# A change to a kernel

A Trainium2 kernel in raw Bass. Each change is traced through the code before it is run; then its result is given, and at the end why.

## The inputs

From the reference program:

~~~python
kernel_name = 'mk_hybrid_d1_jaxref_r8_66f085'
~~~

The reference program's inputs, by name, type and shape:

~~~text
L0_attn_a_Q: float32 [8, 1024, 128]
L0_attn_a_rot_w: float32 [3, 128]
L0_attn_a_scale: float32 [1]
L0_attn_a_bias: float32 []
L0_attn_b_W_in: float32 [772, 128]
L0_attn_b_conv_w: float32 [512, 4]
L0_attn_b_conv_b: float32 [512]
L0_attn_b_dt_bias: float32 [4]
L0_attn_b_A_log: float32 [4]
L0_attn_b_D: float32 [4]
L0_attn_b_norm_w: float32 [256]
L0_attn_b_W_out: float32 [128, 256]
L0_ffn_gate_w: float32 [128, 8]
L0_ffn_gate_b: float32 [8]
L0_ffn_sw1: float32 [1, 128, 256]
L0_ffn_sb1: float32 [1, 256]
L0_ffn_sw2: float32 [1, 128, 128]
L0_ffn_sb2: float32 [1, 128]
L0_ffn_rw1: float32 [8, 128, 256]
L0_ffn_rb1: float32 [8, 256]
L0_ffn_rw2: float32 [8, 128, 128]
L0_ffn_rb2: float32 [8, 128]
~~~

## The kernel

This version passes the check below. Parts that the changes do not touch are left out, as marked.

~~~python
import concourse.bass as bass
from concourse import mybir
from contextlib import ExitStack
N_W = 15
N_TPC = 8
N_DVE = 12
SPN = 15
def hybrid_block_kernel(nc: bass.Bass, Q: bass.AP, rot_w: bass.AP, scale: bass.AP, bias: bass.AP,
                        W_in: bass.AP, conv_w: bass.AP, conv_b: bass.AP, dt_bias: bass.AP, A_log: bass.AP,
                        D_skip: bass.AP, norm_w: bass.AP, W_out: bass.AP, gate_w: bass.AP, gate_b: bass.AP,
                        sw1: bass.AP, sb1: bass.AP, sw2: bass.AP, sb2: bass.AP, rw1: bass.AP, rb1: bass.AP,
                        rw2: bass.AP, rb2: bass.AP, masks: bass.AP, out: bass.AP):
# ... lines 13 to 18 left out
    T = S // P
# ... lines 20 to 36 left out
    with ctx:
# ... lines 38 to 45 left out
        ident, swap, upto, after = (mk[:, n, :] for n in range(4))
# ... lines 47 to 123 left out
        HT = T // 2
# ... lines 125 to 172 left out
        names = """ld_x ld_w ld_m ld_s su_w su_bc su_bcs su_rot su_mf su_m su_tap su_tp su_tpc su_dve su_fin su_n2
# ... lines 174 to 176 left out
            m_cv m_pz m_zc m_U m_L m_lx m_bt m_xb m_G m_gm m_mt m_xdt m_xw m_hc m_in m_ie m_y1 m_y2 m_y4 m_sq m_ms
# ... lines 178 to 185 left out
        def reached(eng, sm, value):
            if not (isinstance(value, int) and value <= 0):
# ... lines 188 to 217 left out
        def _(pool):
# ... lines 219 to 260 left out
                    pool.wait_ge(s["f_xa%d" % k], g * NA + j + 1)
                    if j > 1:
                        pool.wait_ge(s["f_as%d" % k], g * (NA - 1) + j - 1)
                    pool.tensor_tensor(wsum[:, par, 0, :], wsum[:, par, 0, :], wsum[:, par, j, :],
                                       ALU.add).then_inc(s["f_as%d" % k], 1)
                def group(g, par, late, last):
                    if not last:
                        rows_lo(g + 1, 1 - par)
                    for j in range(1, NA - 1):
                        sum_weighed(g, par, j)
                    if not late:
                        power(g + 2)
                    sum_weighed(g, par, NA - 1)
                power(0)
                rows_lo(0, 0)
                power(1)
                group(0, 0, False, False)
                group(1, 1, False, False)
                with pool.Fori(1, NG // 2 - 1) as i:
                    group(2 * i, 0, False, False)
                    group(2 * i + 1, 1, False, False)
                group(NG - 2, 0, True, False)
                group(NG - 1, 1, True, True)
            experts(0)
            def rows_power_half(b, hf):
                h = slice(hf * HT, (hf + 1) * HT)
                pool.wait_ge(s["m_ve"], b * 2 + hf + 1)
                pool.tensor_tensor(rstd[:, h], ve[:, h], half[:, 0:HT], ALU.pow).then_inc(s["m_rs"], 1)
            def steps_of_a(b, hf, c):
                q = b * 2 + hf
                pool.wait_ge(s["m_al"], q + 1)
                reached(pool, s["m_L"], q * HT + c - 1)
                up = upto.unsqueeze(1).broadcast_to([P, H, P])
                pool.tensor_tensor(Uh[:, c % 2], up, fp(ahr[:, hf, c, :]).unsqueeze(2).broadcast_to([P, H, P]),
                                   ALU.mult).then_inc(s["m_U"], 1)
                pool.tensor_tensor(Ul[:, c % 2], up, fp(alr[:, hf, c, :]).unsqueeze(2).broadcast_to([P, H, P]),
                                   ALU.mult).then_inc(s["m_U"], 1)
            def root(n, t):
                pool.wait_ge(s["m_ms"], n + 1)
                pool.tensor_tensor(yrs[:, t:t + 1], yms[:, t:t + 1], half[:, 0:1], ALU.pow).then_inc(s["m_rr"], 1)
            def sequence(b, first, last):
                for t in range(T):
                    hf, c = divmod(t, HT)
                    q, n = b * 2 + hf, b * T + t
                    x4 = xb[:, c % 2, 0:DI].rearrange("p (h e) -> p h e", h=H)
                    pool.wait_ge(s["m_xb"], n + 1)
                    reached(pool, s["m_ie"], n - 1)
                    pool.tensor_tensor(xdt[:, c % 2], x4, dtv[:, hf, c, :].unsqueeze(2).broadcast_to([P, H, HD]),
                                       ALU.mult).then_inc(s["m_xdt"], 1)
                    pool.wait_ge(s["m_dec"], q + 1)
                    pool.wait_ge(s["m_xdt"], n + 1)
                    reached(pool, s["m_st"], n - 1)
                    pool.tensor_tensor(xw[:, c % 2], xdt[:, c % 2], dec[:, hf, 1, c, :].unsqueeze(2).broadcast_to([P, H, HD]),
                                       ALU.mult).then_inc(s["m_xw"], 1)
                    if t == 0:
                        pool.wait_ge(s["m_h0"], b + 1)
                    reached(pool, s["m_h"], n)
                    pool.tensor_tensor(hc[:], hst[:, c % 2], dec[:, hf, 2, c, :].unsqueeze(2).broadcast_to([P, H, HD]),
                                       ALU.mult).then_inc(s["m_hc"], 1)
                    nb, nh = (b, 1) if hf == 0 else (b + 1, 0)
                    more = not (last and hf == 1)
                    if c == HT - 1 and more:
                        steps_of_a(nb, nh, 0)
                    if not (first and t == 0):
                        root(n - 1, (t - 1) % T)
                    if c + 2 < HT:
                        steps_of_a(b, hf, c + 2)
                    if c == HT - 1 and more:
                        steps_of_a(nb, nh, 1)
                    if c == 1 and not last:
                        rows_power_half(b + 1, hf)
                if last:
                    root(b * T + T - 1, T - 1)
            rows_power_half(0, 0)
            rows_power_half(0, 1)
            steps_of_a(0, 0, 0)
            steps_of_a(0, 0, 1)
            sequence(0, True, False)
            with pool.Fori(1, B - 1) as b:
                sequence(b, False, False)
            sequence(B - 1, False, True)
            experts(1)
        @block.scalar
        def _(act):
            act.dma_start(wi, W_in[0:6 * P].rearrange("(k p) d -> p k d", p=P)).then_inc(s["ld_w"], 16)
            act.dma_start(wid[:], W_in[6 * P:6 * P + H]).then_inc(s["ld_w"], 16)
            act.dma_start(cw[:], conv_w.rearrange("(k p) w -> p k w", p=P)).then_inc(s["ld_w"], 16)
            act.dma_start(cols[2 * NX + 2:], conv_b.rearrange("(k p) -> k p", p=P)).then_inc(s["ld_w"], 16)
            act.dma_start(wos[:], W_out).then_inc(s["ld_w"], 16)
            act.dma_start(cols[2 * NX:2 * NX + 2], norm_w.rearrange("(k p) -> k p", p=P)).then_inc(s["ld_w"], 16)
            act.dma_start(w1s[:, NE, :], sw1[0]).then_inc(s["ld_w"], 16)
            act.dma_start(w1s[:, 0:NE, :], rw1.rearrange("e d f -> d e f")).then_inc(s["ld_w"], 16)
            act.dma_start(w2s[:, NE, :], sw2[0]).then_inc(s["ld_w"], 16)
            act.dma_start(w2s[:, 0:NE, :], rw2.rearrange("e f d -> f e d")).then_inc(s["ld_w"], 16)
            act.dma_start(cols[2 * NE:2 * NX], sb1.rearrange("e (k f) -> (e k) f", f=F)).then_inc(s["ld_w"], 16)
            act.dma_start(cols[0:2 * NE], rb1.rearrange("e (k f) -> (e k) f", f=F)).then_inc(s["ld_w"], 16)
            act.dma_start(b2[0:NE, :], rb2).then_inc(s["ld_w"], 16)
            act.dma_start(b2[NE:NX, :], sb2).then_inc(s["ld_w"], 16)
            act.dma_start(gws[:], gate_w).then_inc(s["ld_w"], 16)
            act.wait_ge(s["su_bcs"], 1)
            act.activation(negA[:], bc[:, R_AL:R_AL + H], ACT.Exp).then_inc(s["su_fin"], 1)
            def rows_hi(b, k, banks=(0, 1)):
                for h in range(2):
                    act.wait_ge(s[k + "_tr"], b * 2 + h + 1)
                    act.activation(kh[:, h * 512:(h + 1) * 512], PS[:, banks[h], :], ACT.Copy).then_inc(s[k + "_kh"], 1)
            def rows_full(b, k, banks=(0, 1)):
                for h in range(2):
                    act.activation(xTf[:, h * 512:(h + 1) * 512], PS[:, banks[h], :], ACT.Copy).then_inc(s[k + "_xf"], 1)
            def queries(b):
                for h in range(2):
                    act.wait_ge(s["a_qp"], b * 2 + h + 1)
                    act.activation(qh[:, h * 512:(h + 1) * 512], PS[:, 2 + h, :], ACT.Copy).then_inc(s["a_qh"], 1)
            def values(b):
                for h in range(2):
                    act.wait_ge(s["a_vp"], b * 2 + h + 1)
                    act.activation(vf[:, 4 * h:4 * h + 4, :], PS[:, 4 + h, :].rearrange("p (t d) -> p t d", t=4),
                                   ACT.Copy).then_inc(s["a_vf"], 1)
            def exps(b, t):
                act.wait_ge(s["a_nb"], b * T + t + 1)
                reached(act, s["a_pt"], b * T + t - 1)
                reached(act, s["a_cl"], b * 2 - 1 + (t >= 4))
                act.activation(Pr[:, t % 2, :], PS[:, 2 * (t % 2):2 * (t % 2) + 2, :], ACT.Exp,
                               bias=nbias[:, t:t + 1], accum_out=lsum[:, t:t + 1]).then_inc(s["a_ex"], 1)
            def attend(b, last):
                for t in range(T):
                    if t + 1 < T:
                        exps(b, t + 1)
                    act.wait_ge(s["a_pt"], b * T + t + 1)
                    reached(act, s["a_pv"], b * T + t - 1)
                    act.activation(PT[:, t % 2, :], PS[:, 4:6, :].rearrange("p a n -> p (a n)"),
                                   ACT.Copy).then_inc(s["a_ptc"], 1)
                    if t == T - 2 and not last:
                        rows_hi(b + 1, "a")
                        rows_full(b + 1, "a")
# ... lines 395 to 407 left out
            def experts(k):
# ... lines 409 to 450 left out
                def group(g, par, first, last):
                    for e in range(NX):
# ... lines 453 to 455 left out
                        elif not last:
                            silu(g + 1, 0, 1 - o)
                        if e == 0 and not first:
# ... lines 459 to 466 left out
                            if e == 3:
                                rows_t(g + 1, 1 - par)
                            if e == 6:
                                gate(g + 1)
                    if last:
                        weigh(g, NX - 1, par, o)
                group(0, 0, True, False)
                group(1, 1, False, False)
                with act.Fori(1, NG // 2 - 1) as i:
                    group(2 * i, 0, False, False)
                    group(2 * i + 1, 1, False, False)
                group(NG - 2, 0, False, False)
                group(NG - 1, 1, False, True)
            experts(0)
            def rows_both(b, hf):
                h = slice(hf * HS, (hf + 1) * HS)
                act.wait_ge(s["m_tr"], b * 2 + hf + 1)
                act.activation(kh[:, h], PS[:, 1, :], ACT.Copy).then_inc(s["m_kh"], 1)
                act.activation(xTf[:, h], PS[:, 1, :], ACT.Copy).then_inc(s["m_xf"], 1)
            def softplus_exp(b, hf):
                act.wait_ge(s["m_sp"], (b * 2 + hf) * SPN + 2)
                act.activation(sp[:, 2], sp[:, 1], ACT.Exp).then_inc(s["m_ex1"], 1)
            def decays(b, hf):
                act.wait_ge(s["m_cs"], b * 2 + hf + 1)
                act.activation(dec[:, hf], PS[:, 4, 2 * P:2 * P + 3 * HT * H].rearrange("p (k c h) -> p k c h", k=3, c=HT),
                               ACT.Exp).then_inc(s["m_dec"], 1)
            def projected(b, hf, c):
                j = (b * 2 + hf) * HT + c
                act.wait_ge(s["m_px"], j + 1)
                act.activation(pj[:, c, PAD + hf * HS:PAD + (hf + 1) * HS], PS[:, 0, :],
                               ACT.Copy).then_inc(s["m_pj"], 1)
                act.activation(cv[:, hf, c, :], PS[:, 0, :], ACT.Copy, scale=cw[:, c, PAD:TAPS]).then_inc(s["m_t3"], 1)
                act.wait_ge(s["m_pz"], j + 1)
                act.activation(zs[:, hf, c, :], PS[:, 1, 0:DI], ACT.Copy).then_inc(s["m_zc"], 1)
            def silus(b, hf):
                q = b * 2 + hf
                act.wait_ge(s["m_zc"], (q + 1) * HT)
                act.activation(zs[:, hf], zs[:, hf], ACT.Silu).then_inc(s["m_cv"], 1)
                for k in range(4):
                    act.wait_ge(s["m_cn"], 3 * (q * HT + k + 1))
                    act.activation(cv[:, hf, k, :], cv[:, hf, k, :], ACT.Silu,
                                   bias=cb[:, k:k + 1]).then_inc(s["m_cv"], 1)
            def turned(n):
                act.wait_ge(s["m_yt"], n + 1)
                act.activation(yT[:], PS[:, 7, 0:2 * P].rearrange("p (k n) -> p k n", k=2),
                               ACT.Copy).then_inc(s["m_ytc"], 1)
            def decay_matrix(n, c):
                act.wait_ge(s["m_L"], n + 1)
                reached(act, s["m_mt"], n - 1)
                act.activation(Lx[:, c % 2], PS[:, 2, :].rearrange("p (h t) -> p h t", h=H),
                               ACT.Exp).then_inc(s["m_lx"], 1)
            def channels(n, c):
                act.wait_ge(s["m_bt"], n + 1)
                reached(act, s["m_ie"], n - 1)
                reached(act, s["m_st"], n - 1)
                act.activation(xb[:, c % 2, :], PS[:, 3, 0:3 * P], ACT.Copy).then_inc(s["m_xb"], 1)
            def square(n, t):
                act.wait_ge(s["m_y4"], n + 1)
                act.activation(yq[:], yb[:, 2, :], ACT.Square, accum_out=ysq[:, t:t + 1]).then_inc(s["m_sq"], 1)
            def sequence(b, first, last):
                for t in range(T):
# ... lines 528 to 547 stand in the diff
                        channels(n + 1, 0)
                if last:
                    square(b * T + T - 1, T - 1)
                    turned(b * T + T - 1)
            rows_both(0, 0)
            rows_both(0, 1)
            softplus_exp(0, 0)
            for c in range(HT):
                projected(0, 0, c)
            decays(0, 0)
            decay_matrix(0, 0)
            silus(0, 0)
            channels(0, 0)
            sequence(0, True, False)
            with act.Fori(1, B - 1) as b:
                sequence(b, False, False)
            sequence(B - 1, False, True)
            experts(1)
        @block.tensor
        def _(pe):
            pe.wait_ge(s["ld_s"], 16 * 8)
            pe.wait_ge(s["su_dve"], 1)
            pe.matmul(PS[:, 7, 0:NR], ones[0:1, :], row[:], start=True, stop=True).then_inc(s["su_bc"], 1)
            pe.wait_ge(s["ld_m"], 16)
            pe.wait_ge(s["ld_w"], 16 * N_W)
            for k in range(4):
                m = pe.transpose(PS[:, 0, k * P:(k + 1) * P], wi[:, 2 + k, :], ident)
            m.then_inc(s["su_tp"], 1)
            pe.transpose(PS[:, 2, 0:P], wi[:, 0, :], ident)
            pe.transpose(PS[:, 2, P:2 * P], wi[:, 1, :], ident)
            pe.transpose(PS[:, 2, 2 * P:2 * P + H], wid[:], ident[0:H, 0:H]).then_inc(s["su_tp"], 1)
            pe.transpose(PS[:, 3, 0:P], wos[:, 0:P], ident)
            pe.transpose(PS[:, 3, P:2 * P], wos[:, P:2 * P], ident)
            pe.transpose(PS[:, 3, 2 * P:2 * P + NC], cols[:], ident[0:NC, 0:NC]).then_inc(s["su_tp"], 1)
            pe.wait_ge(s["su_m"], 2)
            pe.wait_ge(s["su_tpc"], N_TPC)
            pe.wait_ge(s["su_bcs"], 1)
            def rows_t(b):
                for t in range(T):
                    pe.wait_ge(s["a_xn"], b * T + t + 1)
                    if t == 0:
                        reached(pe, s["a_ex"], b * T - 1)
                    m = pe.transpose(PS[:, t // 4, (t % 4) * P:(t % 4 + 1) * P], xn[:, t, :], ident)
                    if t % 4 == 3:
                        m.then_inc(s["a_tr"], 1)
            def queries(b):
                reached(pe, s["a_ex"], b * T)
                for h in range(2):
                    pe.wait_ge(s["a_kh"], b * 2 + h + 1)
                    pe.wait_ge(s["a_kl"], b * 2 + h + 1)
                    c = slice(h * 512, (h + 1) * 512)
                    mm3(pe, PS[:, 2 + h, :], Mh[:], Ml[:], kh[:, c], kl[:, c]).then_inc(s["a_qp"], 1)
            def values(b):
                pe.wait_ge(s["a_xf"], b * 2 + 2)
                reached(pe, s["a_ptc"], b * T)
                for t in range(T):
                    m = pe.matmul(PS[:, 4 + t // 4, (t % 4) * P:(t % 4 + 1) * P], xTf[:, t * P:(t + 1) * P],
                                  Mf[:, 1, :], start=True, stop=True)
                    if t % 4 == 3:
                        m.then_inc(s["a_vp"], 1)
            def scores(b, t):
# ... lines 609 to 625 left out
            def attend(b, last):
                for t in range(T):
# ... lines 628 to 638 left out
                    elif t == T - 2 and not last:
# ... lines 640 to 656 left out
            def experts(k):
# ... lines 658 to 671 left out
                    pe.wait_ge(s["f_cw%d" % k], g + 1)
                    for t in range(G4):
                        m = pe.transpose(PS[0:NX, 7, t * P:(t + 1) * P], cwt[:, par, t, :], ident)
                    m.then_inc(s["f_ct%d" % k], 1)
                def hidden(g, e, par, o):
                    reached(pe, s["f_g%d" % k], g * NX + e - 1)
                    if e == 0:
                        pe.wait_ge(s["f_xh%d" % k], g + 1)
                        pe.wait_ge(s["f_xl%d" % k], g + 1)
                    for j in range(2):
                        w = slice(j * F, (j + 1) * F)
                        m = mm3(pe, PS[:, 2 * o + j, :], w1h[:, e, w], w1l[:, e, w], fxh[:, par, :], fxl[:, par, :])
                    m.then_inc(s["f_h%d" % k], 1)
                def output(g, e, o):
                    pe.wait_ge(s["f_g%d" % k], g * NX + e + 1)
                    output_read(pe, k, g, e - 2)
                    if e == NX - 1:
                        pe.wait_ge(s["f_ctc%d" % k], g + 1)
                    for t in range(G4):
                        c = slice(t * P, (t + 1) * P)
                        if e == NX - 1:
                            pe.matmul(PS[:, 4 + o, c], cwT[:, t, :], b2[:], start=True, stop=False)
                        m = pe.matmul(PS[:, 4 + o, c], gf[:, o, c], w2s[:, e, :], start=(e != NX - 1), stop=True)
                    m.then_inc(s["f_o%d" % k], 1)
                if k == 0:
                    pe.wait_ge(s["su_w"], 2)
                    pe.wait_ge(s["a_x"], 2 * B)
                else:
                    pe.wait_ge(s["m_x"], NT)
                rows_t(0)
                gate(0)
                hidden(0, 0, 0, 0)
                def group(g, par, last):
                    for e in range(NX):
                        o = (par * NX + e) % 2
                        if e + 1 < NX:
                            hidden(g, e + 1, par, 1 - o)
                        elif not last:
                            hidden(g + 1, 0, 1 - par, 1 - o)
                        output(g, e, o)
                        if e == 2:
                            gate_t(g, par)
                        if not last:
                            if e == 2:
                                rows_t(g + 1)
                            if e == 4:
                                gate(g + 1)
                group(0, 0, False)
                group(1, 1, False)
                with pe.Fori(1, NG // 2 - 1) as i:
                    group(2 * i, 0, False)
                    group(2 * i + 1, 1, False)
                group(NG - 2, 0, False)
                group(NG - 1, 1, True)
            experts(0)
            pe.wait_ge(s["f_x0"], NG * NV)
            pe.wait_ge(s["f_xa0"], NG * NA)
            pe.wait_ge(s["f_xw0"], NG)
            def rows_t2(b, hf):
                q = b * 2 + hf
# ... lines 732 to 738 stand in the diff
            def steps(b, hf):
                q = b * 2 + hf
                pe.wait_ge(s["m_xf"], q + 1)
                reached(pe, s["m_gm"], (q - 1) * HT + 1)
                for c in range(HT):
                    x0 = (hf * HT + c) * P
                    m = pe.matmul(PS[:, 4, P + c * H:P + (c + 1) * H], xTf[:, x0:x0 + P], wdt[:],
                                  start=True, stop=True)
                m.then_inc(s["m_dp"], 1)
            def sums(b, hf):
                q = b * 2 + hf
                pe.wait_ge(s["m_dt"], q * 2 + 2)
                reached(pe, s["m_gm"], q * HT)
                a_all = av[:, hf].rearrange("p c h -> p (c h)")
                for j, w in enumerate((upto, after, ones[:])):
                    m = pe.matmul(PS[:, 4, 2 * P + j * HT * H:2 * P + (j + 1) * HT * H], w, a_all, start=True, stop=True)
                m.then_inc(s["m_cs"], 1)
            def project(b, hf, c):
                q = b * 2 + hf
                j = q * HT + c
                if c == 0:
                    pe.wait_ge(s["m_kl"], q + 1)
                    pe.wait_ge(s["m_kh"], q + 1)
                reached(pe, s["m_t3"], j)
# ... lines 763 to 769 stand in the diff
            def turn(n):
                pe.wait_ge(s["m_y4"], n + 1)
                pe.transpose(PS[:, 7, 0:P], yb[:, 2, 0:P], ident)
                pe.transpose(PS[:, 7, P:2 * P], yb[:, 2, P:2 * P], ident).then_inc(s["m_yt"], 1)
            def leave(n):
                pe.wait_ge(s["m_ytc"], n + 1)
                pe.matmul(PS[:, 7, 0:D], yT[:, 0, :], woT[:, 0, :], start=True, stop=False)
                pe.matmul(PS[:, 7, 0:D], yT[:, 1, :], woT[:, 1, :], start=False, stop=True).then_inc(s["m_o"], 1)
            def decay_logs(n, c):
                pe.wait_ge(s["m_U"], n * 2 + 2)
                reached(pe, s["m_lx"], n)
                pe.matmul(PS[:, 2, :], after_r[:], Uh[:, c % 2], start=True, stop=False)
                pe.matmul(PS[:, 2, :], after_r[:], Ul[:, c % 2], start=False, stop=True).then_inc(s["m_L"], 1)
            def products(b, hf, c, more):
                q = b * 2 + hf
                k = slice(c * P, (c + 1) * P)
                if c == 0:
                    pe.wait_ge(s["m_cv"], q * 5 + 5)
                    pe.wait_ge(s["m_dec"], q + 1)
                if c == 1 and more:
                    pe.wait_ge(s["m_sp"], (q + 1) * SPN + 1)
                reached(pe, s["m_gm"], q * HT + c)
                pe.matmul(PS[:, 4, 0:P], cv[:, hf, 2, k], cv[:, hf, 3, k], start=True, stop=True).then_inc(s["m_G"], 1)
            def turn_channels(b, hf, c):
                q = b * 2 + hf
                n = q * HT + c
                if c == 0:
                    pe.wait_ge(s["m_cv"], q * 5 + 4)
                reached(pe, s["m_xb"], n)
                for m in range(3):
                    p = pe.transpose(PS[:, 3, m * P:(m + 1) * P], cv[:, hf, m, c * P:(c + 1) * P], ident)
                p.then_inc(s["m_bt"], 1)
            def sequence(b, first, last):
                for t in range(T):
                    hf, c = divmod(t, HT)
                    q, n = b * 2 + hf, b * T + t
                    nb, nh = (b, 1) if hf == 0 else (b + 1, 0)
                    more = not (last and hf == 1)
                    k = slice(c * P, (c + 1) * P)
                    if t == 0:
                        pe.wait_ge(s["m_h0"], b + 1)
# ... lines 811 to 818 stand in the diff
                            steps(nb, nh)
                    if c < HT - 1:
                        decay_logs(n + 1, c + 1)
                        turn_channels(b, hf, c + 1)
                        products(b, hf, c + 1, more)
                    reached(pe, s["m_y2"], n)
                    pe.wait_ge(s["m_mt"], n + 1)
                    pe.wait_ge(s["m_xdt"], n + 1)
                    for h in range(H):
                        e = slice(h * HD, (h + 1) * HD)
                        pe.matmul(PS[:, 5, e], Ddiag[:, h, :], xb[:, c % 2, e], start=True, stop=False)
                        m = pe.matmul(PS[:, 5, e], MT[:, c % 2, h, :], xdt[:, c % 2, h, :], start=False, stop=True)
                    m.then_inc(s["m_ie"], 1)
                    pe.wait_ge(s["m_xw"], n + 1)
                    pe.wait_ge(s["m_xb"], n + 1)
                    pe.wait_ge(s["m_y1"], n + 1)
                    pe.matmul(PS[:, 6, DI:2 * DI], xb[:, c % 2, DI:DI + P], xw[:, c % 2].rearrange("p h e -> p (h e)"),
                              start=True, stop=True).then_inc(s["m_st"], 1)
                    if not (first and t == 0):
                        reached(pe, s["m_x"], n - 1)
                        turn(n - 1)
                    if c == HT - 1 and more:
                        sums(nb, nh)
# ... lines 842 to 847 stand in the diff
                if last:
                    n = b * T + T - 1
                    pe.wait_ge(s["m_x"], n)
                    turn(n)
                    leave(n)
            rows_t2(0, 0)
            rows_t2(0, 1)
            steps(0, 0)
            for c in range(HT):
                project(0, 0, c)
            sums(0, 0)
            decay_logs(0, 0)
            turn_channels(0, 0, 0)
            products(0, 0, 0, True)
            sequence(0, True, False)
            with pe.Fori(1, B - 1) as b:
                sequence(b, False, False)
            sequence(B - 1, False, True)
            experts(1)
        @block.vector
        def _(dve):
            dve.wait_ge(s["su_bc"], 1)
            dve.tensor_copy(bc[:], PS[:, 7, 0:NR]).then_inc(s["su_bcs"], 1)
            chain = [0]
            def link(ins):
                chain[0] += 1
                ins.then_inc(s["su_rot"], 1)
                dve.wait_ge(s["su_rot"], chain[0])
            dve.wait_ge(s["su_bcs"], 1)
            dve.wait_ge(s["ld_s"], 16 * 8)
            dve.wait_ge(s["ld_m"], 16)
            link(dve.reciprocal(s2[:, 1:2], bc[:, R_SC:R_SC + 1]))
            link(dve.tensor_scalar(s2[:, 0:1], s2[:, 1:2], 2.0, None, ALU.mult))
            link(dve.tensor_scalar(s2[:, 1:2], s2[:, 0:1], bc[:, R_BI:R_BI + 1], None, ALU.add))
            link(dve.tensor_tensor(rn[:, 0, :], rr[:, :, 0], rr[:, :, 0], ALU.mult))
            link(dve.tensor_tensor(rn[:, 1, :], rr[:, :, 1], rr[:, :, 1], ALU.mult))
            dve.tensor_tensor(rn[:, 2, :], rn[:, 0, :], rn[:, 1, :], ALU.add).then_inc(s["su_n2"], 1)
            dve.wait_ge(s["su_mf"], 1)
            cs, sn = rn[:, 4, :], rn[:, 5, :]
            link(dve.tensor_tensor(cs, rr[:, :, 0], rn[:, 3, :], ALU.mult))
            link(dve.tensor_tensor(sn, rr[:, :, 1], rn[:, 3, :], ALU.mult))
            link(dve.tensor_tensor(rn[:, 6, 0:1], sn[:, 0:1], sn[:, 1:2], ALU.mult))
            link(dve.tensor_tensor(rn[:, 6, 1:2], cs[:, 0:1], sn[:, 1:2], ALU.mult))
            link(dve.scalar_tensor_tensor(rn[:, 7, 0:1], cs[:, 0:1], cs[:, 1:2], rn[:, 6, 0:1], ALU.mult, ALU.add))
            link(dve.scalar_tensor_tensor(rn[:, 7, 1:2], sn[:, 0:1], cs[:, 1:2], rn[:, 6, 1:2], ALU.mult, ALU.subtract))
            link(dve.tensor_scalar(rn[:, 7, 0:2], rn[:, 7, 0:2], s2[:, 0:1], None, ALU.mult))
            for j, (c1, s1) in enumerate(((rn[:, 7, 0:1], rn[:, 7, 1:2]), (cs[:, 2:3], sn[:, 2:3]))):
                link(dve.tensor_scalar(Mt[:, j, :], ident, c1, None, ALU.mult))
                link(dve.scalar_tensor_tensor(Mf[:, j, :], swap, s1, Mt[:, j, :], ALU.mult, ALU.add))
            dve.tensor_copy(Mh[:], Mf[:, 0, :]).then_inc(s["su_m"], 1)
            dve.wait_ge(s["su_m"], 1)
            dve.tensor_tensor(Ml[:], Mf[:, 0, :], fp(Mh[:]), ALU.subtract).then_inc(s["su_m"], 1)
            dve.tensor_copy(after_r[:], after).then_inc(s["su_rot"], 1)
            chain[0] += 1
            dve.wait_ge(s["su_fin"], 1)
            link(dve.tensor_scalar(negA[:], negA[:], -1.0, None, ALU.mult))
            dve.tensor_tensor(Ddiag[:], ident.unsqueeze(1).broadcast_to([P, H, P]),
                              bc[:, R_D:R_D + H].unsqueeze(2).broadcast_to([P, H, P]), ALU.mult).then_inc(s["su_rot"], 1)
            chain[0] += 1
            for k, (hi, lo, w) in enumerate(((wxh, wxl, CC), (wzh, wzl, DI))):
# ... lines 908 to 981 left out
            def attend(b, first, last):
                for t in range(T):
# ... lines 984 to 987 left out
                    if t == 1 and not first:
# ... lines 989 to 1018 left out
            def experts(k):
                def rows(g, gate_g=None, par=0, n=0):
                    if isinstance(g, int) and g == 0:
# ... lines 1022 to 1038 left out
                def gate(g, par, n, upto_n):
                    def each(v):
                        return v.unsqueeze(2).broadcast_to([P, G4, NE])
                    for n in range(n, upto_n):
# ... lines 1043 to 1047 left out
                        elif n == 1:
                            m = dve.tensor_reduce(g1[:, 0, :], lg[:, 0], AX.X, ALU.max)
                        elif n == 2:
                            m = dve.tensor_tensor(lg[:, 1], lg[:, 0], each(g1[:, 0, :]), ALU.subtract)
                        elif n == 3:
                            m = dve.scalar_tensor_tensor(lg[:, 3], lg[:, 1], 0.0, rank[:], ALU.is_ge, ALU.mult)
                        elif n == 4:
                            m = dve.tensor_reduce(g1[:, 1, :], lg[:, 3], AX.X, ALU.max)
                        elif n == 5:
                            m = dve.tensor_tensor(lg[:, 4], lg[:, 3], each(g1[:, 1, :]), ALU.is_equal)
                        elif n == 6:
                            m = dve.scalar_tensor_tensor(lg[:, 5], lg[:, 4], -BIG, lg[:, 1], ALU.mult, ALU.add)
                        elif n == 7:
                            m = dve.tensor_reduce(g1[:, 2, :], lg[:, 5], AX.X, ALU.max)
                        elif n == 8:
                            m = dve.tensor_tensor(lg[:, 6], lg[:, 5], each(g1[:, 2, :]), ALU.is_ge)
                        elif n == 9:
                            m = dve.tensor_tensor(lg[:, 7], lg[:, 6], rank[:], ALU.mult)
                        elif n == 10:
                            m = dve.tensor_reduce(g1[:, 3, :], lg[:, 7], AX.X, ALU.max)
                        elif n == 11:
                            m = dve.tensor_tensor(lg[:, 8], lg[:, 7], each(g1[:, 3, :]), ALU.is_equal)
                        elif n == 12:
                            m = dve.tensor_tensor(lg[:, 9], lg[:, 8], lg[:, 4], ALU.add)
                        elif n == 13:
                            dve.wait_ge(s["f_th%d" % k], g + 1)
                            m = dve.tensor_scalar(lg[:, 10], lg[:, 2], -1.0, 1.0, ALU.mult, ALU.add)
                        elif n == 14:
                            m = dve.reciprocal(lg[:, 11], lg[:, 10])
                        elif n == 15:
                            m = dve.scalar_tensor_tensor(lg[:, 10], lg[:, 2], 1.0, lg[:, 11], ALU.add, ALU.mult)
                        elif n == 16:
                            m = dve.tensor_reduce(g1[:, 4, :], lg[:, 10], AX.X, ALU.add)
                        elif n == 17:
                            m = dve.reciprocal(g1[:, 5, :], g1[:, 4, :])
                        elif n == 18:
# ... lines 1084 to 1115 left out
                def group(g, par, first, late, last):
                    for e in range(NX):
# ... lines 1118 to 1121 left out
                        if e == 0 and not first:
# ... lines 1123 to 1127 left out
                        if e == 2 and not first:
# ... lines 1129 to 1170 left out
            def softplus(b, hf, first, end):
                q = b * 2 + hf
                for n in range(first, end):
# ... lines 1174 to 1179 left out
                    elif n == 1:
                        m = dve.scalar_tensor_tensor(sp[:, 1], sp[:, 0], -1.0, sp[:, 0], ALU.mult, ALU.min)
                    elif n == 2:
                        dve.wait_ge(s["m_ex1"], q + 1)
                        m = dve.tensor_scalar(sp[:, 3], sp[:, 2], 2.0, None, ALU.add)
                    elif n == 3:
                        m = dve.reciprocal(sp[:, 4], sp[:, 3])
                    elif n == 4:
                        m = dve.tensor_tensor(sp[:, 5], sp[:, 2], sp[:, 4], ALU.mult)
                    elif n == 5:
                        m = dve.tensor_tensor(sp[:, 6], sp[:, 5], sp[:, 5], ALU.mult)
                    elif n == 6:
                        m = dve.tensor_scalar(sp[:, 7], sp[:, 6], 2.0 / 17, None, ALU.mult)
                    elif n < SPN - 1:
                        m = dve.scalar_tensor_tensor(sp[:, 7], sp[:, 7], 2.0 / (29 - 2 * n), sp[:, 6], ALU.add, ALU.mult)
                    elif n == SPN - 1:
                        m = dve.scalar_tensor_tensor(sp[:, 7], sp[:, 7], 2.0, sp[:, 5], ALU.add, ALU.mult)
                    elif n == SPN:
                        dve.scalar_tensor_tensor(dtv[:, hf], sp[:, 0], 0.0, sp[:, 7], ALU.max,
                                                 ALU.add).then_inc(s["m_dt"], 1)
                    elif n == SPN + 1:
                        dve.wait_ge(s["m_dt"], q * 2 + 1)
                        dve.tensor_tensor(av[:, hf], dtv[:, hf], negA[:].unsqueeze(1).broadcast_to([P, HT, H]),
                                          ALU.mult).then_inc(s["m_dt"], 1)
                    elif n == SPN + 2:
                        dve.wait_ge(s["m_dt"], q * 2 + 2)
                        dve.tensor_copy(ahr[:, hf], av[:, hf]).then_inc(s["m_a"], 1)
                    else:
                        dve.wait_ge(s["m_a"], q + 1)
                        dve.tensor_tensor(alr[:, hf], av[:, hf], fp(ahr[:, hf]), ALU.subtract).then_inc(s["m_al"], 1)
                    if n < SPN:
                        m.then_inc(s["m_sp"], 1)
            def tap(b, hf, c, w):
                j = (b * 2 + hf) * HT + c
                if w == 0:
                    dve.wait_ge(s["m_pj"], j + 1)
                    dve.wait_ge(s["m_t3"], j + 1)
                reached(dve, s["m_cn"], j * 3 + w)
                dve.scalar_tensor_tensor(cv[:, hf, c, :], pj[:, c, hf * HS + w:hf * HS + w + HS], cw[:, c, w:w + 1],
                                         cv[:, hf, c, :], ALU.mult, ALU.add).then_inc(s["m_cn"], 1)
            def heads(v):
                return v.rearrange("p (h e) -> p h e", h=H)
            def state_0(b):
                reached(dve, s["m_hc"], b * T)
                reached(dve, s["m_in"], b * T)
                reached(dve, s["m_h"], b * T)
                dve.memset(hst[:, 0], 0.0).then_inc(s["m_h0"], 1)
            def leave(n, t):
                dve.wait_ge(s["m_rr"], n + 1)
                dve.wait_ge(s["m_o"], n + 1)
                xt = X[:, n, :]
                dve.scalar_tensor_tensor(xt, PS[:, 7, 0:D], yrs[:, t:t + 1], xt, ALU.mult,
                                         ALU.add).then_inc(s["m_x"], 1)
            def within(n, c):
                dve.wait_ge(s["m_G"], n + 1)
                reached(dve, s["m_mt"], n)
                dve.tensor_tensor(Gm, PS[:, 4, 0:P], upto, ALU.mult).then_inc(s["m_gm"], 1)
                dve.wait_ge(s["m_gm"], n + 1)
                dve.wait_ge(s["m_lx"], n + 1)
                reached(dve, s["m_ie"], n - 1)
                dve.tensor_tensor(MT[:, c % 2], Lx[:, c % 2], Gm.unsqueeze(1).broadcast_to([P, H, P]),
                                  ALU.mult).then_inc(s["m_mt"], 1)
            def mean_square(n, t):
                dve.wait_ge(s["m_sq"], n + 1)
                dve.tensor_scalar(yms[:, t:t + 1], ysq[:, t:t + 1], 1.0 / DI, EPS, ALU.mult,
                                  ALU.add).then_inc(s["m_ms"], 1)
            def sequence(b, first, last):
                for t in range(T):
                    hf, c = divmod(t, HT)
                    q, n = b * 2 + hf, b * T + t
                    nb, nh = (b, 1) if hf == 0 else (b + 1, 0)
                    more = not (last and hf == 1)
                    dve.wait_ge(s["m_in"], n + 1)
                    dve.wait_ge(s["m_dec"], q + 1)
                    dve.tensor_tensor(heads(yb[:, 0, :]), heads(PS[:, 6, 0:DI]),
                                      dec[:, hf, 0, c, :].unsqueeze(2).broadcast_to([P, H, HD]),
# ... lines 1256 to 1263 stand in the diff
                            softplus(nb, nh, 0, 2)
                    dve.wait_ge(s["m_st"], n + 1)
                    dve.wait_ge(s["m_hc"], n + 1)
                    dve.tensor_tensor(hst[:, 1 - c % 2], heads(PS[:, 6, DI:2 * DI]), hc[:],
                                      ALU.add).then_inc(s["m_h"], 1)
                    if t == T - 1 and not last:
                        state_0(b + 1)
                    if more:
                        tap(nb, nh, c, 1)
                    if more and c in (1, 2):
                        softplus(nb, nh, (2, 8)[c - 1], (8, SPN)[c - 1])
                    if not last:
                        if c == 0:
                            norm_half(b + 1, hf)
                        if c == 1:
# ... lines 1279 to 1284 stand in the diff
                    dve.wait_ge(s["m_ie"], n + 1)
                    dve.tensor_tensor(yb[:, 1, :], PS[:, 5, 0:DI], yb[:, 0, :], ALU.add).then_inc(s["m_y2"], 1)
                    if more:
                        tap(nb, nh, c, 2)
                    dve.wait_ge(s["m_y2"], n + 1)
                    if c == 0:
                        dve.wait_ge(s["m_cv"], q * 5 + 5)
                    reached(dve, s["m_yt"], n)
                    reached(dve, s["m_sq"], n)
                    dve.tensor_tensor(yb[:, 2, :], yb[:, 1, :], zs[:, hf, c, :], ALU.mult).then_inc(s["m_y4"], 1)
                    if not (first and t == 0):
                        leave(n - 1, (t - 1) % T)
                    if c == HT - 1 and more:
                        within(n + 1, 0)
                if last:
                    mean_square(b * T + T - 1, T - 1)
                    leave(b * T + T - 1, T - 1)
            dve.wait_ge(s["f_x0"], NG * NV)
            dve.wait_ge(s["f_xw0"], NG)
            for k in range(4):
                dve.memset(pj[:, k, 0:PAD], 0.0).then_inc(s["m_cn0"], 1)
            dve.wait_ge(s["m_cn0"], 4)
            norm_half(0, 0)
            norm_half(0, 1)
            norm_half_2(0, 0)
            norm_half_2(0, 1)
            rows_lo_half(0, 0)
            rows_lo_half(0, 1)
            softplus(0, 0, 0, SPN + 4)
            for c in range(HT):
                for w in range(PAD):
                    tap(0, 0, c, w)
            state_0(0)
            within(0, 0)
            sequence(0, True, False)
            with dve.Fori(1, B - 1) as b:
                sequence(b, False, False)
            sequence(B - 1, False, True)
            experts(1)
_INS = ['L0_attn_a_Q', 'L0_attn_a_rot_w', 'L0_attn_a_scale', 'L0_attn_a_bias', 'L0_attn_b_W_in',
        'L0_attn_b_conv_w', 'L0_attn_b_conv_b', 'L0_attn_b_dt_bias', 'L0_attn_b_A_log', 'L0_attn_b_D',
        'L0_attn_b_norm_w', 'L0_attn_b_W_out', 'L0_ffn_gate_w', 'L0_ffn_gate_b', 'L0_ffn_sw1', 'L0_ffn_sb1',
        'L0_ffn_sw2', 'L0_ffn_sb2', 'L0_ffn_rw1', 'L0_ffn_rb1', 'L0_ffn_rw2', 'L0_ffn_rb2']
def kernel(**inputs):
    import numpy as _np
    import concourse.bacc as _bacc
    from concourse import mybir as _mybir
    from concourse.bass_utils import run_bass_kernel_spmd as _run
    nc = _bacc.Bacc("TRN2", target_bir_lowering=False, num_devices=1)
    arrays, args = {}, []
    def give(name, a):
        arrays[name] = a
        args.append(nc.dram_tensor(name, a.shape, _mybir.dt.from_np(a.dtype), kind="ExternalInput").ap())
    for name in _INS:
        a = _np.ascontiguousarray(inputs[name])
        give(f"in_{name}_dram", a.reshape(1, 1) if a.ndim == 0 else a)
    n = 128
    r, c = _np.arange(n)[:, None], _np.arange(n)[None, :]
    swap = _np.where((r % 2 == 0) & (c == r + 1), 1.0, 0.0) - _np.where((r % 2 == 1) & (c == r - 1), 1.0, 0.0)
    give("in_masks_dram", _np.ascontiguousarray(
        _np.stack([_np.eye(n), swap, r <= c, r > c], axis=1).astype(_np.float32)))
# ... lines 1346 to 1349 left out
~~~

## The check

Each version is built for the chip and then run in the instruction-level simulator with its race detector on. The run must end, and the outputs must be finite and agree with the reference within bounds. A version can fail by a data race, a semaphore race, a deadlock, NaN or inf, wrong values, a read of memory that it has not written, or a refusal by the build. The simulator fills memory that was never written with NaN and refuses most reads of bytes that still belong to an earlier tile.

## Change 1, to the kernel above

~~~diff
--- before.py
+++ after.py
@@ -528,20 +528,19 @@
                     hf, c = divmod(t, HT)
                     n = b * T + t
                     nb, nh = (b, 1) if hf == 0 else (b + 1, 0)
-                    if not (first and t == 0):
-                        square(n - 1, (t - 1) % T)
-                    if c == 2 and not last:
+                    if c == 3 and not last:
                         rows_both(b + 1, hf)
                     if not (last and hf == 1):
                         if c == 1:
                             softplus_exp(nb, nh)
                         projected(nb, nh, c)
-                    if not (first and t == 0):
-                        turned(n - 1)
                     if c < HT - 1:
                         decay_matrix(n + 1, c + 1)
                         channels(n + 1, c + 1)
-                    elif not (last and hf == 1):
+                    if not (first and t == 0):
+                        square(n - 1, (t - 1) % T)
+                        turned(n - 1)
+                    if c == HT - 1 and not (last and hf == 1):
                         decays(nb, nh)
                         decay_matrix(n + 1, 0)
                         silus(nb, nh)
@@ -732,7 +731,7 @@
                 pe.wait_ge(s["m_xn"], (q + 1) * HT)
                 reached(pe, s["m_xf"], q)
                 if not (isinstance(q, int) and q < 2):
-                    pe.wait_ge(s["m_zc"], (q - 1) * HT + 2)
+                    pe.wait_ge(s["m_zc"], (q - 1) * HT + 3)
                 for t in range(HT):
                     m = pe.transpose(PS[:, 1, t * P:(t + 1) * P], xn[:, hf * HT + t, :], ident)
                 m.then_inc(s["m_tr"], 1)
@@ -763,7 +762,7 @@
                 h, w = slice(hf * HS, (hf + 1) * HS), slice(c * P, (c + 1) * P)
                 mm3(pe, PS[:, 0, :], wxh[:, w], wxl[:, w], kh[:, h], kl[:, h]).then_inc(s["m_px"], 1)
                 reached(pe, s["m_zc"], j)
-                if c == (0 if isinstance(q, int) and q == 0 else 2):
+                if c == (0 if isinstance(q, int) and q == 0 else 3):
                     pe.wait_ge(s["m_xf"], min(q + 2, 2 * B) if isinstance(q, int) else q + 2)
                 x0 = hf * HS + c * P
                 mm3(pe, PS[:, 1, 0:DI], kh[:, x0:x0 + P], kl[:, x0:x0 + P], wzh[:], wzl[:]).then_inc(s["m_pz"], 1)
@@ -811,8 +810,6 @@
                     reached(pe, s["m_h"], n)
                     pe.matmul(PS[:, 6, 0:DI], cv[:, hf, 3, k], hst[:, c % 2].rearrange("p h e -> p (h e)"),
                               start=True, stop=True).then_inc(s["m_in"], 1)
-                    if c == 2 and not last:
-                        rows_t2(b + 1, hf)
                     if more:
                         project(nb, nh, c)
                         if c == 0:
@@ -842,6 +839,8 @@
                         decay_logs(n + 1, 0)
                     if not (first and t == 0):
                         leave(n - 1)
+                    if c == 2 and not last:
+                        rows_t2(b + 1, hf)
                     if c == HT - 1 and more:
                         turn_channels(nb, nh, 0)
                         products(nb, nh, 0, True)
@@ -1256,8 +1255,6 @@
                                       ALU.mult).then_inc(s["m_y1"], 1)
                     if more and c == 3:
                         softplus(nb, nh, SPN, SPN + 4)
-                    if not (first and t == 0):
-                        mean_square(n - 1, (t - 1) % T)
                     if more:
                         tap(nb, nh, c, 0)
                         if c == 0:
@@ -1279,6 +1276,8 @@
                             norm_half_2(b + 1, hf)
                         if c == 3:
                             rows_lo_half(b + 1, hf)
+                    if not (first and t == 0):
+                        mean_square(n - 1, (t - 1) % T)
                     if c < HT - 1:
                         within(n + 1, c + 1)
                     dve.wait_ge(s["m_y1"], n + 1)
~~~

### Trace

1. Hunks in order.
- ACT `sequence`: `square(n-1)` and `turned(n-1)` move behind `decay_matrix(n+1)` and `channels(n+1)`; `rows_both(b+1, hf)` moves from c==2 to c==3. Touches yb, ysq, yT, kh, xTf, banks 1, 2, 3, 7, and m_sq, m_ytc, m_kh, m_xf.
- PE `rows_t2`: the m_zc threshold goes from +2 to +3 (bank 1).
- PE `project`: the m_xf wait moves from c==2 to c==3.
- PE `sequence`: `rows_t2` leaves its place ahead of `project`.
- PE `sequence`: `rows_t2` reappears after `leave(n-1)`, still at c==2.
- DVE `sequence`: `mean_square(n-1)` leaves its place ahead of `tap(.., 0)`.
- DVE `sequence`: it reappears after the norm and rows_lo block, before `within(n+1)`. Touches ysq, yms, m_ms.

2. ACT, trip t=1, n=1 (the slices c+2 and 1, 2, 3 indicate HT=4). Does the later square block its predecessors? `decay_matrix(2)` wants m_L >= 3 from PE `decay_logs(2, 2)`, which wants m_U >= 6. Pool issues those in `steps_of_a(.., 2)` at t=0, where no root is executed. `channels(2)` wants m_bt >= 3 and m_ie, m_st >= 1, all available from PE step 0 and the early part of step 1. Then `square(0)` wants m_y4 >= 1, produced by DVE at t=0. `turned(0)` wants m_yt >= 1 from PE `turn(0)` after m_st of step 1. DVE's y4 at t=1 wants m_sq >= 1 and m_yt >= 1, so yb[:, 2] is not overwritten early. The ACT move closes by itself.

3. Bank 1. Can `rows_t2` meet an unread z product? At b=0, hf=0, c=2 it handles q=2: m_zc >= (2-1)*4+3 = 7. ACT's startup gives 4, and t=0, 1, 2 give 5, 6, 7, each in `projected` ahead of the square. So chunks 0 to 2 are read first. PE then does `project(0, 1, 3)` at t=3: q=1, m_xf >= 3. ACT at c==3 calls `rows_both(1, 0)` first (m_tr >= 3, already produced at the end of PE step 2), raising m_xf to 3, and only then `projected`. No circle, and the bank is read before the new z. In the last block hf=0, q=2B-1 and the min gives 2B, which the previous block's `rows_both` reaches. Middle Fori trips use q+2, the same count. kh half hf is rewritten while `project(nb, nh)` reads the other half.

4. DVE `mean_square(n-1)`: what consumes it? Pool's `root(n-1)` does: `pool.wait_ge(s["m_ms"], n + 1)`, with argument n-1, means m_ms >= n. What does Pool issue after root? At c==1: `steps_of_a(b, hf, c + 2)` and then `rows_power_half(b + 1, hf)`. That last call writes `rstd[:, h]` from `ve[:, h]` and increments m_rs.

5. Hand run at b=0, t=1, n=1. Pool: xdt, xw, hc, then `root(0, 0)`, waiting for m_ms >= 1. No m_ms increment exists yet: at t=0 `not (first and t == 0)` skips mean_square. `rows_power_half(1, 0)` sits behind that wait on Pool, so m_rs stays at 2, from the two startup calls.
DVE: y1, tap 0, m_h, tap 1, `softplus(.., 2, 8)`, then the c==1 branch `norm_half_2(b + 1, hf)` = `norm_half_2(1, 0)`, and only after it `mean_square(0, 0)`, the first m_ms increment.

6. Does `norm_half_2(1, 0)` need the new rstd? Its body is left out. The printed lines bound it: PE's `rows_t2` at c==2 waits `m_xn` >= (q+1)*HT for the normalised rows; rstd for this half is written only by `rows_power_half`, issued at c==1; Pool and ACT's printed sequences never write xn; `norm_half` runs at c==0, before the power; `rows_lo_half` runs at c==3, after the transposes need the rows. So scaling by rstd falls to `norm_half_2`, behind an m_rs wait of 3. The startup order (`norm_half` twice, then `norm_half_2` twice, with `rows_power_half` on Pool) fits.

7. The circle: DVE in `norm_half_2(1, 0)` waits for m_rs >= 3; Pool would give it after `root(0, 0)`, which waits for m_ms >= 1; DVE would give that after `norm_half_2`. Before the change `mean_square` preceded the norm block and ACT's square was early, so it was open. ACT's square(0) can complete but does not help.

8. Softplus in the same stretch: n=2 wants m_ex1, from ACT `softplus_exp` at c==1 ahead of `projected`; it depends on neither m_ms nor square. It closes.

9. Weighing: banks, m_xf, m_zc and yb hold. The m_ms/m_rs circle is met at the second chunk of the first batch on every schedule, resting on an unseen wait that the dataflow practically forces. Without that wait, `norm_half_2` would race with Pool's write. The forecast is that the run stops with Pool and DVE waiting on each other.

Verdict before the run: it deadlocks (chance of passing: 4 in 100).

### Result

The version deadlocked.

~~~text
DeadlockException: Deadlock detected!
simulate(): machine quiescent with 6 timeline(s) still parked — deadlock:
  Core 0: PL waits for DVE, DVE waits for PL.
  The program has branches, so an instruction said to be still to come may never run.
  Core 0: PL is stuck at I-327 (TensorTensor, kernel.py:300): m_ms (Sem185) is 0 and must be >= 1. DVE I-8742 (TensorScalarPtr, kernel.py:1243) would add 1, but comes 5 instructions after I-8736, where DVE is stuck; 23 more instructions would add to it.
  Core 0: DVE is stuck at I-8736 (EventSemaphore, just before kernel.py:1162): m_rs (Sem147) is 2 and must be >= 3. PL I-333 (TensorTensor, kernel.py:288) would add 1, but comes 4 instructions after I-327, where PL is stuck; 3 more instructions would add to it.
  Core 0: SP is stuck at I-11026 (FusedRegOps, just before kernel.py:214): f_xw1 (Sem243) is 0 and must be >= 1. DVE I-10234 (TensorTensor, kernel.py:1108) would add 1, but comes 802 instructions after I-8736, where DVE is stuck; 5 more instructions would add to it.
  Core 0: ACT is stuck at I-1763 (EventSemaphore, just before kernel.py:516): m_L (Sem169) is 3 and must be >= 4. PE I-4769 (Matmult, kernel.py:781) would add 1, but comes 2 instructions after I-4767, where PE is stuck; 20 more instructions would add to it.
  Core 0: PE is stuck at I-4767 (EventSemaphore, just before kernel.py:780): m_U (Sem168) is 6 and must be >= 8. PL I-330 (TensorTensor, kernel.py:294) would add 1, but comes 2 instructions after I-327, where PL is stuck; 41 more instructions would add to it.
~~~

## Trying a fix

Steps 5 to 7 found this circle: DVE at I-8736 has m_rs 2 and needs 3; Pool at I-327 has m_ms 0 and needs 1. Pool's `rows_power_half` must precede `root`; moving that call spares the moved `mean_square`. PE, ACT and SP only follow.

~~~diff
--- before.py
+++ after.py
@@ -322,4 +322,6 @@
                     if c == HT - 1 and more:
                         steps_of_a(nb, nh, 0)
+                    if c == 1 and not last:
+                        rows_power_half(b + 1, hf)
                     if not (first and t == 0):
                         root(n - 1, (t - 1) % T)
@@ -328,6 +330,4 @@
                     if c == HT - 1 and more:
                         steps_of_a(nb, nh, 1)
-                    if c == 1 and not last:
-                        rows_power_half(b + 1, hf)
                 if last:
                     root(b * T + T - 1, T - 1)
~~~

At c == 1 Pool needs only m_ve, which `norm_half` at c == 0 likely raises, so m_rs reaches 3 before `root` waits for m_ms. DVE then leaves `norm_half_2` and issues `mean_square`. Counts and operands stay the same. The remaining risk is a second fault behind the first: `rows_lo_half` at c == 3, partly unseen, now relies on later transposes and `rows_both`. Their printed waits form no circle, so a pass is likely. Chance of passing: 88 in 100.

The patched version passed the check.

The run confirms that with `rows_power_half` ahead of `root` the simulator run ends with values in bounds; the patched version was not run on a chip. The patch cures the circle, drops no wait and keeps the whole change. It gives up an order: `root` and `steps_of_a(b, hf, c + 2)` at c == 1 now follow the power and its m_ve wait. That `norm_half` raises m_ve was a guess at left-out lines. The body of `rows_lo_half` is left out whole, not partly, so its own waits could not be weighed before the run. "must precede `root`" is too strong: `mean_square` ahead of the norm block would also open the circle. No hunk was tested alone.

## Why change 1 failed

The rule that decides: a circle of waits cannot end when, on each of two engines, the instruction that the other needs stands behind the wait, since each engine goes through its waits in program order. It follows from the message and the printed order. Before the change `mean_square` ran ahead of the norm block, so `root` could finish and the power behind it followed. The Trainium skill's page on debugging hangs names unsatisfiable semaphore waits as a usual cause, so a chip would hang too (not run).

The trace in hindsight. The forecast was right, and by the true cause: steps 4, 5 and 7 decide and hold. Recounted for the steps beside them: m_zc >= 7 after 4 + 3, m_xf >= 3, and m_U >= 6 for `decay_logs(2, 2)`. Step 6 inferred the m_rs wait of the left-out `norm_half_2` from dataflow, and the message confirms that wait. It also confirms step 7's "ACT's square(0) can complete": ACT is parked in `decay_matrix(3, 3)`, a step past it. The patched version keeps the lines on bank 1 and m_xf that step 3 weighed, and its pass supports that step.

To carry over. When a change puts a producer behind a call on its own engine that waits on another engine, list what that other engine queues behind its wait for the producer, and check whether the call's own supplier is in that list.
